# A change to a kernel

A Trainium2 kernel in raw Bass. Each change is traced through the code before it is run; then its result is given, and at the end why.

## The inputs

From the reference program:

~~~python
kernel_name = 'mk_conv_preact_d2_conv_nchw512_r2_324dd7'
~~~

The reference program's inputs, by name, type and shape:

~~~text
x: float32 [4, 256, 32, 32]
L0_conv_h_qkv_w: float32 [256, 384]
L0_conv_h_proj_w: float32 [128, 128]
L0_conv_h_proj_b: float32 [128]
L0_conv_l_q_w: float32 [256, 128]
L0_conv_l_kv_w: float32 [256, 256]
L0_conv_l_proj_w: float32 [128, 128]
L0_conv_l_proj_b: float32 [128]
L1_conv_weight: float32 [256, 256, 3, 3]
L1_conv_bias: float32 [256]
L1_conv_mask_weight: float32 [256]
L1_conv_filter: float32 [256, 1]
~~~

## The kernel

This version passes the check below. Parts that the changes do not touch are left out, as marked.

~~~python
from contextlib import ExitStack
import concourse.bass as bass
from concourse import mybir
F32 = mybir.dt.float32
F32R = mybir.dt.float32r
I32 = mybir.dt.int32
ALU = mybir.AluOpType
ACT = mybir.ActivationFunctionType
AX_X = mybir.AxisListType.X
P = 128
B, C, H, W = 4, 256, 32, 32
KT = C // P
HW = H * W
WS = 2
NW = WS * WS
HG, WG = H // WS, W // WS
G = HG * WG
HALF = 512
HEADS, HD = 4, 32
SCALE = HD ** -0.5
MT = G // P
LT = HEADS * MT
SC = 3 * HD
SM = SC + 2
NB = HW // P
TAPS = 9
POS = 4
ROWS = 3
WT = W // 2
RING = 3
GROUP = 8
EPS = 1e-5
ROUND = 12582912.0
MAGIC = 0x5F3759DF
IX_SUM = float(W * H * (H + 1) // 2)
LIN = 2.0 / (H - 1)
C_ID, C_GRP, C_HEAD, C_ONE = 0, P, 2 * P, 2 * P + HD
C_IX = C_ONE + HD
C_POS = C_IX + H
C_ALL = C_POS + H
SEL_COLS = NW * P
WQ, WK, WV, WLQ, WLK, WLV = (P * i for i in range(6))
WCOLS = 6 * P
SPLITS = (slice(WLQ, WLK), slice(WLK, WCOLS), slice(WQ, WLQ))
LA_SLOT = (0, 1, 2, 0, 1, 2, 0, 1)
ST_SLOT = (0, 1, 0, 1, 1, 0, 2, 1)
PB_SLOT = (0, 1, 0, 2)
V_SUM, V_DIFF, V_LEFT, V_RIGHT = range(POS)
EVENTS = KT * POS
POS_MM = KT * ROWS * 3
OUT_MM = POS * POS_MM
CONV_MM = KT * OUT_MM
ROW_ORDER = ((0, -1, 1), (-1, 1, 0))
LAST_ORDER = tuple((o, pos) for phase in range(2) for o in range(KT) for pos in range(2 * phase, 2 * phase + 2))
LAST_STORE = [max(LAST_ORDER.index((o, pos)) for pos in range(POS)) + 1 for o in range(KT)]
RAW_TAPS = TAPS * C
EARLY = 8
REST = (4, 3, 5, 3, 4, 8)
FRONT = (0, 0, 0, 0, 8, 5, 5, 5, 5, 5, 6, 10, 23)
WARM = (5, 0, 0, 0, 0, 0, 6, 1, 2, 4, 4)
N_GN, N_MASK, N_SOFT, N_POOL, N_BLOCKS, N_FOLD = 20, 17, 7, 4, 3, 4
GN_SENT, SOFT_READ = 4, 2
def wait_count(eng, sem, n):
    if not (isinstance(n, int) and n <= 0):
        eng.wait_ge(sem, n)
class Chain:
    def __init__(self, eng, sem, length, image):
        self.eng, self.sem, self.base, self.length, self.n = eng, sem, image * length, length, 0
    def __call__(self, ins):
        self.n += 1
        ins.then_inc(self.sem, 1)
        if self.n < self.length:
            self.eng.wait_ge(self.sem, self.base + self.n)
def build(nc, x, wqkv, whp, wlp, bh, bl, cw, cb, mw, filt, consts, selectors, out):
    with ExitStack() as ctx:
        def sb(name, shape, dt=F32):
            return ctx.enter_context(nc.sbuf_tensor(name, shape, dt))
        def sem(name):
            return ctx.enter_context(nc.semaphore(name))
        xy = sb("xy", [P, RING * KT * HW])
        cst = sb("cst", [P, C_ALL])
        sel = sb("sel", [P, NW, P], F32R)
        w_hi = sb("w_hi", [P, KT, WCOLS], F32R)
        w_lo = sb("w_lo", [P, KT, WCOLS], F32R)
# ... lines 85 to 90 left out
        xn = sb("xn", [P, KT, HW])
        p_w = sb("p_w", [P, HW], F32R)
        pool_hi, pool_lo = [p_w[:, i * KT * G:(i + 1) * KT * G].rearrange("p (k g) -> p k g", k=KT) for i in range(2)]
        q_w = sb("q_w", [P, HW])
        k_w = sb("k_w", [P, HW])
        v_w = sb("v_w", [P, HW])
        qs = sb("qs", [P, HEADS, HW], F32R)
        ks = sb("ks", [P, HEADS, G], F32R)
        lv = sb("lv", [P, MT, P])
        probs_at = nc.sbuf_base
        probs = sb("probs", [P, LT, HW])
        qk = probs[:, LT - NW:LT, :]
        xn_hi, xn_lo = [nc.alloc_sbuf_tensor_at(name, [P, KT, HW], F32R, offset=probs_at + (LT - NW + i * KT) * HW * 4)
# ... lines 104 to 123 left out
        mv = [sb(f"mv{i}", [P, KT, 2]) for i in range(2)]
# ... lines 125 to 129 left out
        cps = ctx.enter_context(nc.psum_tensor("cps", [P, 2, HALF], F32))
        slot = [ctx.enter_context(nc.psum_tensor(f"slot{i}", [P, 2, HALF], F32)) for i in range(3)]
# ... lines 132 to 140 left out
        gn_c = [sem("gn1_c"), sem("gn2_c")]
# ... lines 142 to 159 left out
        pb_pe, pv_ready = sem("pb_pe"), sem("pv_ready")
        pv_pool, pv_dve = sem("pv_pool"), sem("pv_dve")
        st_pe, st_exp = sem("st_pe"), sem("st_exp")
# ... lines 163 to 170 left out
        def img(b, k, lo=0, n=HW):
            at = (b % RING) * KT * HW + k * HW + lo
            return xy[:, at:at + n]
        def run(step):
            for b in range(B):
                step(b, b == 0, b == B - 1)
        @block.sync
        def _(sp):
            def load(b):
                for k in range(KT):
                    sp.dma_start(img(b, k), x[b, k]).then_inc(x_in[b] if b else x_in[0][k], 16)
            load(0)
            sp.dma_start(cst[:], consts).then_inc(cst_in, 16)
            for c0, src in zip((WQ, WLQ, WLK), wqkv):
                for k in range(KT):
# ... lines 186 to 189 left out
            def store(b, o):
                sp.wait_ge(conv_out, b * EVENTS + (LAST_STORE[o] if b == B - 1 else (o + 1) * POS))
                sp.dma_start(out[b, o], img(b, o)).then_inc(out_done, 16)
            def stack(b):
                def queries(part, parts, half, done):
                    n = slice(half * HALF, (half + 1) * HALF)
                    sp.dma_start(qs[HD * part:HD * (part + 1), :, n].bitcast(F32),
                                 parts[:, n].bitcast(F32)).then_inc(done, 16)
                def keys(part, parts):
                    sp.dma_start(ks[HD * part:HD * (part + 1)].bitcast(F32), parts.bitcast(F32)).then_inc(stacked, 16)
                sp.wait_ge(lq_act, b + 1)
                queries(0, lq_hi, 0, stacked)
# ... lines 202 to 211 left out
            def stack_maxima(b):
                sp.wait_ge(lm_dve, (b + 1) * 2)
                for i, t in enumerate((lm_hi, lm_lo)):
                    sp.dma_start(qs[SC + i:SC + i + 1].bitcast(F32), t.bitcast(F32)).then_inc(max_stacked, 16)
            def step(b, first, last):
                if not first:
                    store(b - 1, 0)
                if not last:
                    stack(b + 1)
                    stack_maxima(b + 1)
                if not first:
                    store(b - 1, 1)
                if b + RING - 1 < B and not first:
                    sp.wait_ge(out_done, b * KT * 16)
                    load(b + RING - 1)
# ... lines 227 to 236 left out
        CONST_LOADS = 8 * 16
        STACK, STACK_LATE, MAX_STACK = 6 * 16, 3 * 16, 2 * 16
        @block.gpsimd
        def _(pool):
            def mask_sum_of(k):
                nc.gpsimd.tensor_tensor(mask[:, k].rearrange("p (h w) -> p h w", h=H),
                                        rw[:, k, 0].unsqueeze(2).to_broadcast([P, H, W]),
                                        rw[:, k, 1].unsqueeze(1).to_broadcast([P, H, W]),
                                        ALU.add).then_inc(msum, 1)
            def mask_sum(b, pooled):
                pool.wait_ge(mask_c, (b + 1) * N_MASK)
                pool.wait_ge(pool_c, pooled * N_POOL)
                for k in range(KT):
                    mask_sum_of(k)
            def products(b):
                for j in range(NW):
                    nc.gpsimd.tensor_tensor(
                        qk[:, j].rearrange("p (n w) -> p n w", n=NW),
                        q_w[:].rearrange("p (n w) -> p n w", n=NW),
                        k_w[:, j * G:(j + 1) * G].unsqueeze(1).to_broadcast([P, NW, G]),
                        ALU.mult).then_inc(prod_ready, 1)
# ... lines 258 to 260 left out
                def link(ins, wait):
                    ins.then_inc(cw_split, 1)
                    if wait:
                        pool.wait_ge(cw_split, done + wait)
                def high(pos, tap):
                    return nc.gpsimd.tensor_scalar(cw_hi[:, k, pos], taps[:, tap], 1.0, 0.0, ALU.mult, ALU.add)
                def low(pos, tap):
                    return nc.gpsimd.tensor_tensor(cw_lo[:, k, pos], taps[:, tap], cw_hi[:, k, pos].bitcast(F32),
                                                   ALU.subtract)
# ... lines 270 to 284 left out
            def step(b, first, last):
                pool.wait_ge(proj_pe, b * 5 + 5)
                pool.wait_ge(qkv_sb, b * 3 + 2)
                wait_count(pool, mask_c, b * N_MASK)
                products(b)
                if first:
                    conv_weights(0, 1)
                    conv_weights(1, 0)
                    conv_weights(1, 1)
                else:
                    mask_sum(b - 1, b + 1)
                    pool.wait_ge(pv_ready, b * NW + 2)
                    nc.gpsimd.tensor_tensor(pv[0], pv[0], pv[1], ALU.add).then_inc(pv_pool, 1)
            nc.gpsimd.memset(l_max[:], 0.0).then_inc(zeroed, 1)
            pool.wait_ge(w_split, 1)
            for i, cols in enumerate(SPLITS):
                if i == 1:
                    pool.wait_ge(gn_c[0], N_GN)
                nc.gpsimd.tensor_tensor(w_lo[:, :, cols], raw_w[:, :, cols], w_hi[:, :, cols].bitcast(F32),
                                        ALU.subtract).then_inc(w_split, 1)
# ... lines 305 to 313 left out
        def _(act):
            def scaled(b, k, t):
                src = img(b, k).rearrange("p (hg a wg b) -> p a b hg wg", hg=HG, a=WS, wg=WG, b=WS)
                dst = t[:, k].rearrange("p (a b hg wg) -> p a b hg wg", a=WS, b=WS, hg=HG)
                for a in range(WS):
                    last = nc.scalar.activation(dst[:, a], src[:, a], ACT.Identity,
                                                bias=gn[0][:, 6, k:k + 1], scale=gn[0][:, 5, k:k + 1])
                return last
            def normalise_first():
                act.wait_ge(gn_c[0], N_GN)
                for k in range(KT):
                    scaled(0, k, xn_hi).then_inc(xhi_ready, 1)
            def normalise(b):
                act.wait_ge(gn_c[0], (b + 1) * N_GN)
                act.wait_ge(xlo_ready, b * KT)
                act.wait_ge(pool_c, b * N_POOL)
                act.wait_ge(pv_dve, b * 2)
                for k in range(KT):
                    scaled(b, k, xn).then_inc(xn_ready, 1)
                act.wait_ge(lpv_pe, b)
                for k in range(KT):
                    act.wait_ge(xn_ready, b * KT + k + 1)
                    nc.scalar.copy(xn_hi[:, k], xn[:, k]).then_inc(xhi_ready, 1)
            def projections(b, first):
                wait_count(act, lpv_pe, b)
                act.wait_ge(proj_pe, b * 5 + 1)
                nc.scalar.copy(lq_hi, flat[0]).then_inc(lq_act, 1)
                act.wait_ge(proj_pe, b * 5 + 2)
                if first:
                    act.wait_ge(w_split, 1 + len(SPLITS))
                nc.scalar.copy(lk_hi, slot[1][:, 0, 0:G]).then_inc(lk_act, 1)
                nc.scalar.activation(lv[:].rearrange("p a b -> p (a b)"), slot[1][:, 1, 0:MT * P], ACT.Copy,
                                     scale=1.0 / NW).then_inc(lk_act, 1)
                wait_count(act, y_ready, b * KT)
                for i, (src, dst) in enumerate(((flat[2], q_w), (flat[0], k_w), (flat_cps if first else flat[1], v_w))):
                    act.wait_ge(proj_pe, b * 5 + i + 3)
                    nc.scalar.copy(dst[:], src).then_inc(qkv_sb, 1)
            def normalise_y_of(b, k):
                nc.scalar.activation(xn[:, k], img(b, k), ACT.Identity, bias=gn[1][:, 6, k:k + 1],
                                     scale=gn[1][:, 5, k:k + 1]).then_inc(yn_ready, 1)
            def normalise_y(b, normalised):
                act.wait_ge(gn_c[1], (b + 1) * N_GN)
                act.wait_ge(xlo_ready, normalised * KT)
                act.wait_ge(pool_c, normalised * N_POOL)
                for k in range(KT):
                    normalise_y_of(b, k)
            def rectify(b, k):
                act.wait_ge(masked, b * KT + k + 1)
                nc.scalar.activation(xn[:, k], mask[:, k], ACT.Relu).then_inc(relu, 1)
            def conv_high(b, phase):
                wait_count(act, conv_pe, (b - 1) * EVENTS + POS + 2 * (phase + 1))
                for k in range(KT):
                    act.wait_ge(v_f32, b * POS + phase * KT + k + 1)
                    conv_high_of(k, phase)
            def conv_high_of(k, phase):
                nc.scalar.copy(v_hi[:, k, 2 * phase:2 * phase + 2].rearrange("p a b -> p (a b)"),
                               mask[:, k]).then_inc(v_act, 1)
            def exp_scores(b, tiles):
                for i in tiles:
                    act.wait_ge(st_pe, b * LT + i + 1)
                    nc.scalar.activation(probs[:, i], flat[ST_SLOT[i]], ACT.Exp, scale=SCALE / NW)\
                        .then_inc(st_exp, 1)
            def step(b, first, last):
                if first:
                    act.wait_ge(w_in, 3 * KT * 16)
                    nc.scalar.copy(w_hi[:], raw_w).then_inc(w_split, 1)
                    normalise_first()
                projections(b, first)
                if not first:
                    normalise_y(b - 1, b + 1)
                    rectify(b - 1, 0)
                act.wait_ge(ssum_pe, b + 1)
                nc.scalar.copy(q_w[:], flat_cps if first else flat[0]).then_inc(ssum_sb, 1)
                if not first:
                    rectify(b - 1, 1)
                act.wait_ge(soft_c, b * N_SOFT + SOFT_READ)
                nc.scalar.activation(s_exp, s_exp, ACT.Exp, scale=SCALE).then_inc(sexp, 1)
                if not first:
                    conv_high(b - 1, 0)
                exp_scores(b, range(2))
                if not first:
                    conv_high(b - 1, 1)
                exp_scores(b, range(2, LT - NW))
                act.wait_ge(pt_pe, b + 1)
                nc.scalar.copy(p_w[:], flat[2]).then_inc(pt_act, 1)
                exp_scores(b, range(LT - NW, LT))
                if not last:
                    normalise(b + 1)
            run(step)
            for k in range(KT):
                act.wait_ge(gn_last[k], N_GN)
                normalise_y_of(B - 1, k)
            for k in range(KT):
                rectify(B - 1, k)
                for phase in range(2):
                    act.wait_ge(conv_pe, (B - 2) * EVENTS + POS + 2 * (phase + 1))
                    act.wait_ge(v_f32, (B - 1) * POS + k * 2 + phase + 1)
                    conv_high_of(k, phase)
        def last_bank(o, pos):
            return ((slot[0], slot[1]), (cps, slot[2]))[o][pos // 2][:, pos % 2]
        @block.vector
        def _(dve):
            class Statistics:
                def __init__(self, b, i, tiles=range(KT), done=None, sums=None, to=2):
                    self.b, self.i, self.tiles = b, i, tiles
                    self.at = slice(tiles[0], tiles[-1] + 1)
                    self.link = Chain(dve, gn_c[i], N_GN, b) if done is None else Chain(dve, done, N_GN, 0)
                    self.sums, self.sums_of = (gn_pe[i], b + 1) if sums is None else (sums, 1)
                    self.to = to
                def of_channels(self):
                    link, s, m, g, at = self.link, st[self.i], mv[self.i], gn[self.i], self.at
                    for k in self.tiles:
                        if self.b == 0 and self.i == 0:
                            dve.wait_ge(x_in[0][k], 16)
                        for half in range(2):
                            last = nc.vector.bn_stats(s[:, k, half], img(self.b, k, half * HALF, HALF))
                    link(last)
                    nc.vector.memset(g[:, 7, at], 0.0)
# ... lines 432 to 435 left out
                    link(nc.vector.tensor_tensor(m[:, at, 1], m[:, at, 1], g[:, 2, at], ALU.add))
                def of_groups(self):
                    dve.wait_ge(self.sums, self.sums_of)
                    n = len(self.tiles)
                    src = slot[self.to][:, 0, 0:2 * n].rearrange("p (k s) -> p s k", s=2)
                    self.link(nc.vector.tensor_copy(gn[self.i][:, 0:2, self.at], src))
                def scale_and_bias(self):
                    link, g = self.link, gn[self.i][:, :, self.at]
                    link(nc.vector.tensor_tensor(g[:, 2], g[:, 0], g[:, 0], ALU.mult))
                    link(nc.vector.scalar_tensor_tensor(g[:, 3], g[:, 1], EPS, g[:, 2], ALU.add, ALU.subtract))
                    link(nc.vector.tensor_scalar(g[:, 4], g[:, 3], -0.5, None, ALU.mult))
                    link(nc.vector.tensor_scalar(g[:, 7].bitcast(I32), g[:, 3].bitcast(I32), 1, None,
                                                 ALU.logical_shift_right))
                    link(nc.vector.tensor_scalar(g[:, 5].bitcast(I32), g[:, 7].bitcast(I32), -1.0, float(MAGIC),
                                                 ALU.mult, ALU.add))
                    for _ in range(3):
                        link(nc.vector.tensor_tensor(g[:, 7], g[:, 5], g[:, 5], ALU.mult))
                        link(nc.vector.tensor_tensor(g[:, 7], g[:, 7], g[:, 4], ALU.mult))
                        link(nc.vector.scalar_tensor_tensor(g[:, 5], g[:, 7], 1.5, g[:, 5], ALU.add, ALU.mult))
                    link(nc.vector.scalar_tensor_tensor(g[:, 6], g[:, 0], -1.0, g[:, 5], ALU.mult, ALU.mult))
                    assert link.n == N_GN
            def split_input(b, tiles=range(KT)):
                wait_count(dve, proj_pe, b * 5)
                for k in tiles:
                    dve.wait_ge(xhi_ready, b * KT + k + 1)
                    dve.wait_ge(xn_ready, b * KT + k + 1)
                    nc.vector.tensor_tensor(xn_lo[:, k], xn[:, k], xn_hi[:, k].bitcast(F32),
                                            ALU.subtract).then_inc(xlo_ready, 1)
            def pooling(b):
                link = Chain(dve, pool_c, N_POOL, b)
                link(nc.vector.tensor_tensor(pool_t, xn[:, :, 0:2 * G], xn[:, :, 2 * G:4 * G], ALU.add))
                link(nc.vector.tensor_tensor(pool_s, pool_t[:, :, 0:G], pool_t[:, :, G:2 * G], ALU.add))
                link(nc.vector.tensor_copy(pool_hi[:], pool_s))
                link(nc.vector.tensor_tensor(pool_lo[:], pool_s, pool_hi[:].bitcast(F32), ALU.subtract))
# ... lines 470 to 520 left out
            def masked_image(b, k):
                dve.wait_ge(msum, b * KT + k + 1)
                dve.wait_ge(yn_ready, b * KT + k + 1)
                nc.vector.scalar_tensor_tensor(mask[:, k], mask[:, k], -1.0, xn[:, k], ALU.max,
                                               ALU.mult).then_inc(masked, 1)
            def made(b, k, phase):
                return b * POS + (k * 2 + phase if b == B - 1 else phase * KT + k)
# ... lines 528 to 544 left out
            def conv_low(b, k, phase):
                dve.wait_ge(v_act, made(b, k, phase) + 1)
                part = slice(2 * phase, 2 * phase + 2)
                nc.vector.tensor_tensor(v_lo[:, k, part].rearrange("p a b -> p (a b)"), mask[:, k],
                                        v_hi[:, k, part].rearrange("p a b -> p (a b)").bitcast(F32),
                                        ALU.subtract).then_inc(v_dve, 1)
            def query_lo(b):
                dve.wait_ge(lq_act, b + 1)
                nc.vector.tensor_tensor(lq_lo, flat[0], lq_hi.bitcast(F32), ALU.subtract).then_inc(lq_dve, 1)
            def key_lo(b):
                dve.wait_ge(lk_act, b * 2 + 2)
                nc.vector.tensor_tensor(lk_lo, slot[1][:, 0, 0:G], lk_hi.bitcast(F32), ALU.subtract).then_inc(lk_dve, 1)
            def maxima(b, blocks):
                for n in blocks:
                    dve.wait_ge(la_pe, b * NB + n + 1)
                    nc.vector.tensor_reduce(l_max[:, bass.ds(n, HEADS, step=NB)],
                                            flat[LA_SLOT[n]].rearrange("p (h m) -> p h m", h=HEADS), AX_X, ALU.max,
                                            negate=True).then_inc(la_max, 1)
            def maxima_parts(b):
                dve.wait_ge(lmt_pe, b + 1)
                rows = slot[2][0:NB * HEADS, 0, 0:P]
                nc.vector.tensor_copy(lm_hi, rows).then_inc(lm_dve, 1)
                dve.wait_ge(lm_dve, b * 2 + 1)
                nc.vector.tensor_tensor(lm_lo, rows, lm_hi.bitcast(F32), ALU.subtract).then_inc(lm_dve, 1)
            def window_softmax(b):
# ... lines 570 to 580 left out
                link(nc.vector.tensor_tensor(e, e, s_hi, ALU.subtract))
            def conv_result(b, events):
                for e in events:
                    o, pos = divmod(e, POS)
                    dve.wait_ge(conv_pe, b * EVENTS + e + 1)
                    if pos >= 2:
                        dve.wait_ge(conv_out, b * EVENTS + o * POS + (V_DIFF, V_SUM)[pos - 2] + 1)
                    y = img(b, o).rearrange("p (m two) -> p two m", two=2)[:, (1, 0, 0, 1)[pos]]
                    if pos < 2:
                        ins = nc.vector.scalar_tensor_tensor(y, cps[:, pos], cbias[:, o:o + 1], y, ALU.add, ALU.add)
                    else:
                        ins = nc.vector.scalar_tensor_tensor(y, cps[:, pos - 2], (1.0, -1.0)[pos - 2], y, ALU.mult,
                                                             ALU.add)
                    ins.then_inc(conv_out, 1)
            def residual(b, k, s):
                dve.wait_ge(out_pe, b * 2 + k + 1)
                y = img(b, k).rearrange("p (hg a wg b) -> p a b hg wg", hg=HG, a=WS, wg=WG, b=WS)
                for n in range(NW):
                    dst = y[:, n // WS, n % WS]
                    last = nc.vector.scalar_tensor_tensor(
                        dst, flat[s][:, n * G:(n + 1) * G].rearrange("p (hg wg) -> p hg wg", hg=HG),
                        bias[:, k:k + 1], dst, ALU.add, ALU.add)
                last.then_inc(y_ready, 1)
            def carry():
                nc.vector.memset(idle[:], 0.0)
            def masks(b):
                dve.wait_ge(y_ready, (b + 1) * KT)
                carry()
                stats = Statistics(b, 1)
                stats.of_channels()
                line_sums(b)
                stats.of_groups()
                stats.scale_and_bias()
            def front(b, older=None, first=False):
                def older_result(e):
                    if older is not None:
                        conv_result(older, (POS + e,))
                query_lo(b)
                key_lo(b)
# ... lines 620 to 622 left out
                maxima(b, range(6))
                older_result(V_SUM)
                maxima(b, range(6, NB))
                maxima_parts(b)
                older_result(V_DIFF)
                if not first:
                    for k in range(KT):
                        masked_image(b - 1, k)
                    conv_tiles(b - 1, 0, 0)
                window_softmax(b)
                if not first:
                    conv_tiles(b - 1, 1, 0)
                older_result(V_LEFT)
                if not first:
                    for k in range(KT):
                        conv_low(b - 1, k, 0)
                    for k in range(KT):
                        conv_tiles(b - 1, k, 1)
                older_result(V_RIGHT)
                if not first:
                    for k in range(KT):
                        conv_low(b - 1, k, 1)
            def step(b, first, last):
                late = b + 1 == RING
                stats = Statistics(b + 1, 0)
                def next_statistics():
                    if not last:
                        dve.wait_ge(x_in[b + 1], KT * 16)
                        stats.of_channels()
                if not late:
                    next_statistics()
                for j in range(NW):
                    if j == 2:
                        if not first:
                            conv_result(b - 1, (V_SUM,))
                        if late:
                            next_statistics()
                        if not last:
                            stats.of_groups()
                    dve.wait_ge(pb_pe, b * NW + j + 1)
                    nc.vector.tensor_tensor(
                        pv[j].rearrange("p (n w) -> p n w", n=NW),
                        flat[PB_SLOT[j]].rearrange("p (n w) -> p n w", n=NW),
                        v_w[:, j * G:(j + 1) * G].unsqueeze(1).to_broadcast([P, NW, G]),
                        ALU.mult).then_inc(pv_ready, 1)
                dve.wait_ge(pv_ready, (b + 1) * NW)
                if first:
                    nc.vector.tensor_tensor(pv[0], pv[0], pv[1], ALU.add).then_inc(pv_pool, 1)
                nc.vector.tensor_tensor(pv[2], pv[2], pv[3], ALU.add).then_inc(pv_dve, 1)
                dve.wait_ge(pv_dve, b * 2 + 1)
                dve.wait_ge(pv_pool, b + 1)
                nc.vector.tensor_tensor(q_w[:], pv[0], pv[2], ALU.add).then_inc(pv_dve, 1)
                if not last:
                    stats.scale_and_bias()
                if not first:
                    conv_result(b - 1, (V_DIFF,))
                link = Chain(dve, blocks_c, N_BLOCKS, b)
                blocks = v_w[:].rearrange("p (n c) -> p n c", c=HD)
                inv = s_den[:].rearrange("p n h -> p (n h)")
                if last:
                    residual(b, 0, 1)
                    dve.wait_ge(y_ready, B * KT - 1)
                    half[0].of_channels()
                for i in range(2):
                    h = slice(i * HALF, (i + 1) * HALF)
                    dve.wait_ge(lden_pe, b * 2 + i + 1)
                    ins = nc.vector.transpose(v_w[:, h], flat[2][:, h])
                link(ins)
                link(nc.vector.reciprocal(inv, blocks[:, :, 0]))
                link(nc.vector.transpose(blocks, inv.unsqueeze(2).to_broadcast([P, HW // HD, HD])))
                if not last:
                    residual(b, 0, 1)
                dve.wait_ge(blocks_c, (b + 1) * N_BLOCKS)
                dve.wait_ge(lpv_pe, b + 1)
                nc.vector.tensor_tensor(k_w[:], flat[0], v_w[:], ALU.mult).then_inc(lnorm, 1)
                if last:
                    half[0].of_groups()
                    half[0].scale_and_bias()
                    residual(b, 1, 2)
                    last_front()
                    return
                split_input(b + 1)
                residual(b, 1, 2)
                pooling(b + 1)
                if not first:
                    conv_result(b - 1, (V_LEFT, V_RIGHT))
                front(b + 1, None if first else b - 1)
            half = [Statistics(B - 1, 1, range(k, k + 1), gn_last[k], gn_last_pe[k], k + 1) for k in range(KT)]
            def last_front():
                b, older = B - 1, B - 2
                dve.wait_ge(y_ready, B * KT)
                half[1].of_channels()
                conv_result(older, (V_LEFT, V_RIGHT))
                line_sums(b, slice(0, 1), mask_last[0])
                mask_parts(b, slice(0, 1), mask_last[0])
                conv_result(older, (POS + V_SUM,))
                half[1].of_groups()
                half[1].scale_and_bias()
                masked_image(b, 0)
                conv_result(older, (POS + V_DIFF,))
                conv_tiles(b, 0, 0)
                line_sums(b, slice(1, 2), mask_last[1])
                conv_low(b, 0, 0)
                conv_tiles(b, 0, 1)
                conv_result(older, (POS + V_LEFT, POS + V_RIGHT))
                conv_low(b, 0, 1)
                mask_parts(b, slice(1, 2), mask_last[1])
# ... lines 730 to 753 left out
            stats.scale_and_bias()
            dve.wait_ge(gn_c[0], N_GN)
            for k in range(KT):
                src = img(0, k).rearrange("p (hg a wg b) -> p a b hg wg", hg=HG, a=WS, wg=WG, b=WS)
# ... lines 758 to 764 left out
            dve.wait_ge(c_in, CONST_LOADS)
            nc.vector.tensor_copy(sel[:].rearrange("p a b -> p (a b)"), raw_sel).then_inc(w_ready, 1)
            nc.vector.memset(ks[SC:SM].bitcast(F32), 1.0).then_inc(ones, 1)
            nc.vector.scalar_tensor_tensor(mwf[:, 2], mwf[:, 1], 1.0, mwf[:, 0], ALU.is_equal,
                                           ALU.mult).then_inc(w_ready, 1)
# ... lines 770 to 776 left out
        def _(pe):
            def mm(dst, lhsT, rhs, start, stop):
                return nc.tensor.matmul(dst, lhsT, rhs, start=start, stop=stop)
            def split_mm(dst, lhsT, rhs, start=True, stop=True):
                mm(dst, lhsT[0], rhs[0], start, False)
                mm(dst, lhsT[0], rhs[1], False, False)
                return mm(dst, lhsT[1], rhs[0], False, stop)
            def halves(i):
                return slice(i * HALF, (i + 1) * HALF)
            class Convolution:
                def __init__(self, b, at=0):
                    self.b, self.at = b, at
                def more(self, n):
                    b = self.b
                    for i in range(self.at, min(self.at + n, CONV_MM)):
                        o, m = divmod(i, OUT_MM)
                        pos, m = divmod(m, POS_MM)
                        k, m = divmod(m, POS_MM // KT)
                        row, part = divmod(m, 3)
                        dy = ROW_ORDER[k][row]
                        begin, end = m == 0 and k == 0, m == POS_MM // KT - 1 and k == KT - 1
                        if m == 0 and o == 0 and pos in (V_SUM, V_LEFT):
                            pe.wait_ge(v_act, b * POS + pos + k + 1)
                            pe.wait_ge(v_dve, b * POS + pos + k + 1)
                        if begin:
                            wait_count(pe, conv_out, b * EVENTS + o * POS + pos - 1)
                        y0, y1 = max(0, -dy), min(H, H - dy)
                        ins = nc.tensor.matmul(cps[:, pos % 2, y0 * WT:y1 * WT],
                                               (cw_hi, cw_hi, cw_lo)[part][:, k, pos, dy + 1, o * P:(o + 1) * P],
                                               (v_hi, v_lo, v_hi)[part][:, k, pos, (y0 + dy) * WT:(y1 + dy) * WT],
                                               start=begin and pos < 2, stop=end, skip_group_check=pos >= 2)
                        if end:
                            ins.then_inc(conv_pe, 1)
                    self.at += n
            def keep_warm(n):
                for _ in range(n):
                    mm(cps[:, 0, 0:C_ALL], cst[:, C_ID:C_ID + P], cst[:, 0:C_ALL], True, True)
            class NoConvolution:
                at = 0
                def more(self, n):
                    pass
            def group_means(b, i):
                pe.wait_ge(gn_c[i], b * N_GN + GN_SENT)
                mm(slot[2][:, 0, 0:2 * KT], cst[:, C_GRP:C_GRP + P], mv[i][:].rearrange("p k s -> p (k s)"),
                   True, True).then_inc(gn_pe[i], 1)
            def group_means_of(k):
                pe.wait_ge(gn_last[k], GN_SENT)
                mm(slot[k + 1][:, 0, 0:2], cst[:, C_GRP:C_GRP + P], mv[1][:, k], True, True).then_inc(gn_last_pe[k], 1)
            def last_convolution(k):
                done = (B - 1) * EVENTS
                for i, (o, pos) in enumerate(LAST_ORDER):
                    if i % POS == 0:
                        pe.wait_ge(v_act, (B - 1) * POS + k * 2 + pos // 2 + 1)
                        pe.wait_ge(v_dve, (B - 1) * POS + k * 2 + pos // 2 + 1)
                    if k == 0 and (o, pos) == (1, V_SUM):
                        pe.wait_ge(conv_out, done)
                    if k == 0 and pos == V_LEFT:
                        pe.wait_ge(gn_last[o], GN_SENT + 1)
                    for m in range(POS_MM // KT):
                        row, part = divmod(m, 3)
                        dy = ROW_ORDER[k][row]
                        y0, y1 = max(0, -dy), min(H, H - dy)
                        ins = nc.tensor.matmul(last_bank(o, pos)[:, y0 * WT:y1 * WT],
                                               (cw_hi, cw_hi, cw_lo)[part][:, k, pos, dy + 1, o * P:(o + 1) * P],
                                               (v_hi, v_lo, v_hi)[part][:, k, pos, (y0 + dy) * WT:(y1 + dy) * WT],
                                               start=k == 0 and m == 0, stop=k == KT - 1 and m == POS_MM // KT - 1)
                    if k == KT - 1:
                        ins.then_inc(conv_pe, 1)
            def project(to, c0, tile_ready=lambda k: None):
                for k in range(KT):
                    tile_ready(k)
                    for i in range(2):
                        last = split_mm(to[:, i], (w_hi[:, k, c0:c0 + P], w_lo[:, k, c0:c0 + P]),
                                        (xn_hi[:, k, halves(i)], xn_lo[:, k, halves(i)]), k == 0, k == KT - 1)
                last.then_inc(proj_pe, 1)
            def pooled_scores(b, i):
                h, t = divmod(i, MT)
                for half in range(2):
                    last = mm(slot[ST_SLOT[i]][:, half], ks[0:SM, h, t * P:(t + 1) * P], qs[0:SM, h, halves(half)],
                              True, True)
                last.then_inc(st_pe, 1)
            def by_head(s, lhsT, ready):
                for half in range(2):
                    for t in range(MT):
                        for h in range(HEADS):
                            last = mm(slot[s][HD * h:HD * (h + 1), half], lhsT(t, h), probs[:, h * MT + t, halves(half)],
                                      t == 0, t == MT - 1)
                    if ready is lden_pe or half == 1:
                        last.then_inc(ready, 1)
            def window_scores(b, to):
                for j in range(NW):
                    pe.wait_ge(prod_ready, b * NW + j + 1)
                    for half in range(2):
                        ins = mm(to[HD * j:HD * (j + 1), half], cst[:, C_HEAD:C_HEAD + HD], qk[:, j, halves(half)],
                                 True, True)
                ins.then_inc(ssum_pe, 1)
            def front(b, conv, first=False):
                starting = not first and isinstance(conv, NoConvolution)
                def tile_ready(k):
                    pe.wait_ge(xhi_ready, b * KT + k + 1)
                    pe.wait_ge(xlo_ready, b * KT + k + 1)
                project(slot[0], WLQ, tile_ready)
                if starting:
                    keep_warm(WARM[10])
# ... lines 881 to 885 left out
                for k in range(KT):
                    split_mm(slot[1][:, 0, 0:G], (w_hi[:, k, WLK:WLK + P], w_lo[:, k, WLK:WLK + P]),
                             (pool_hi[:, k], pool_lo[:, k]), k == 0, k == KT - 1)
                for t in range(MT):
                    m = slice(t * P, (t + 1) * P)
                    for k in range(KT):
                        ins = split_mm(slot[1][:, 1, m], (pool_hi[:, k, m], pool_lo[:, k, m]),
                                       (w_hi[:, k, WLV:WLV + P], w_lo[:, k, WLV:WLV + P]), k == 0, k == KT - 1)
                ins.then_inc(proj_pe, 1)
                if first:
                    pe.wait_ge(w_split, 4)
                else:
                    pe.wait_ge(y_ready, b * KT)
                project(slot[2], WQ)
# ... lines 900 to 911 left out
                for n in range(NB):
# ... lines 913 to 915 left out
                    elif n == 1:
                        if first:
                            pe.wait_ge(lk_act, 2)
                            pe.wait_ge(lk_dve, 1)
                        else:
                            pe.wait_ge(qkv_sb, b * 3 + 3)
                    elif n == 2:
                        if not first:
                            pe.wait_ge(gn_c[1], (b - 1) * N_GN + GN_SENT + 1)
                    else:
                        pe.wait_ge(la_max, b * NB + n - 2)
                    if n == NB // 2:
                        pe.wait_ge(stacked_late, (b + 1) * STACK_LATE)
                    for h in range(HEADS):
                        ins = mm(flat[LA_SLOT[n]][:, h * G:(h + 1) * G], qs[0:SC, h, n * P:(n + 1) * P], ks[0:SC, h],
                                 True, True)
                    ins.then_inc(la_pe, 1)
                    conv.more(FRONT[2 + n])
                    if starting:
                        keep_warm(WARM[1 + n])
                pe.wait_ge(la_max, (b + 1) * NB)
                if first:
                    pe.wait_ge(zeroed, 1)
                nc.tensor.transpose(slot[2][:, 0, 0:P], l_max[:], cst[:, C_ID:C_ID + P]).then_inc(lmt_pe, 1)
                conv.more(FRONT[10])
                if first:
                    pe.wait_ge(qkv_sb, 3)
                window_scores(b, cps if first else slot[0])
                conv.more(FRONT[11])
                pe.wait_ge(ssum_sb, b + 1)
                pe.wait_ge(lm_dve, (b + 1) * 2)
                for n in range(NB):
                    ins = nc.tensor.transpose(slot[2][:, n // 4, (n % 4) * P:(n % 4 + 1) * P],
                                              q_w[:, n * P:(n + 1) * P], cst[:, C_ID:C_ID + P])
                ins.then_inc(stok_pe, 1)
                if first:
                    pe.wait_ge(ones, 1)
                pe.wait_ge(max_stacked, (b + 1) * MAX_STACK)
                for i in range(2):
                    pooled_scores(b, i)
                conv.more(FRONT[12])
                if not first:
                    Convolution(b - 1).more(EARLY)
            def rest(b, first, last):
                conv = NoConvolution() if first else Convolution(b - 1, EARLY)
                conv.more(REST[0])
                for i in range(2, LT - NW):
                    pe.wait_ge(st_exp, b * LT + i - 1)
                    pooled_scores(b, i)
                    conv.more(REST[1])
                pe.wait_ge(soft_c, (b + 1) * N_SOFT)
                for n in range(NB):
                    ins = nc.tensor.transpose(slot[2][:, n // 4, (n % 4) * P:(n % 4 + 1) * P],
                                              s_soft[:, n].rearrange("p j h -> p (j h)"), cst[:, C_ID:C_ID + P])
                ins.then_inc(pt_pe, 1)
                conv.more(REST[2])
                pe.wait_ge(pt_act, b + 1)
                for j in range(NW):
                    if j < 2:
                        pe.wait_ge(st_exp, b * LT + j + 3)
                    elif j == 2:
                        if not last:
                            group_means(b + 1, 0)
                        pe.wait_ge(pv_ready, b * NW + 1)
                    elif not last:
                        pe.wait_ge(gn_c[0], (b + 1) * N_GN + GN_SENT + 1)
                    for half in range(2):
                        ins = mm(slot[PB_SLOT[j]][:, half], sel[:, j], p_w[:, halves(half)], True, True)
                    ins.then_inc(pb_pe, 1)
                    conv.more(REST[3])
                for i in range(LT - NW, LT):
                    if i < LT - 1:
                        pe.wait_ge(pv_ready, b * NW + i - 2)
                    else:
                        pe.wait_ge(st_exp, b * LT + 5)
                    pooled_scores(b, i)
                    conv.more(REST[4])
                def window_out():
                    pe.wait_ge(pv_dve, (b + 1) * 2)
                    for half in range(2):
                        ins = mm(slot[1][:, half], w_out[:, 0], q_w[:, halves(half)], True, True)
                    ins.then_inc(out_pe, 1)
                pe.wait_ge(st_exp, (b + 1) * LT)
                if last:
                    window_out()
                by_head(2, lambda t, h: cst[:, C_ONE:C_ONE + HD], lden_pe)
                if not last:
                    window_out()
                by_head(0, lambda t, h: lv[:, t, HD * h:HD * (h + 1)], lpv_pe)
                if last:
                    pe.wait_ge(y_ready, B * KT - 1)
                    group_means_of(0)
                conv.more(REST[5])
                if first:
                    keep_warm(WARM[9])
                pe.wait_ge(lnorm, b + 1)
                for half in range(2):
                    ins = mm(slot[2][:, half], w_out[:, 1], k_w[:, halves(half)], True, True)
                ins.then_inc(out_pe, 1)
                conv.more(OUT_MM - conv.at)
                return conv
            def step(b, first, last):
                conv = rest(b, first, last)
                if first:
                    pe.wait_ge(cw_ready, 2 * KT)
                if not last:
                    front(b + 1, conv)
                else:
                    conv.more(POS_MM)
                    pe.wait_ge(y_ready, B * KT)
                    group_means_of(1)
                    conv.more(OUT_MM)
            pe.wait_ge(cst_in, 16)
            group_means(0, 0)
            keep_warm(WARM[0])
            pe.wait_ge(w_split, 2)
            pe.wait_ge(gn_c[0], N_GN)
            front(0, NoConvolution(), first=True)
            run(step)
            for k in range(KT):
                last_convolution(k)
def constants():
# ... lines 1038 to 1040 left out
    c[:, C_ID:C_ID + P] = np.eye(P)
    c[:, C_GRP:C_GRP + P] = (p[:, None] // GROUP == p[None] // GROUP) / GROUP
    for h in range(HEADS):
        c[:, C_HEAD + h] = p // HD == h
# ... lines 1045 to 1051 left out
def kernel(x, L0_conv_h_qkv_w, L0_conv_h_proj_w, L0_conv_h_proj_b, L0_conv_l_q_w, L0_conv_l_kv_w, L0_conv_l_proj_w,
# ... lines 1053 to 1070 left out
    t = {n: nc.dram_tensor(n, a.shape, F32, kind="ExternalInput").ap() for n, a in arrays.items()}
    out = nc.dram_tensor("out", (B, KT, P, HW), F32, kind="ExternalOutput").ap()
# ... lines 1073 to 1077 left out
~~~

## The check

Each version is built for the chip and then run in the instruction-level simulator with its race detector on. The run must end, and the outputs must be finite and agree with the reference within bounds. A version can fail by a data race, a semaphore race, a deadlock, NaN or inf, wrong values, a read of memory that it has not written, or a refusal by the build. The simulator fills memory that was never written with NaN and refuses most reads of bytes that still belong to an earlier tile.

## Change 1, to the kernel above

~~~diff
--- before.py
+++ after.py
@@ -43,8 +43,6 @@
 WCOLS = 6 * P
 SPLITS = (slice(WLQ, WLK), slice(WLK, WCOLS), slice(WQ, WLQ))
 LA_SLOT = (0, 1, 2, 0, 1, 2, 0, 1)
-ST_SLOT = (0, 1, 0, 1, 1, 0, 2, 1)
-PB_SLOT = (0, 1, 0, 2)
 V_SUM, V_DIFF, V_LEFT, V_RIGHT = range(POS)
 EVENTS = KT * POS
 POS_MM = KT * ROWS * 3
@@ -55,7 +53,7 @@
 LAST_STORE = [max(LAST_ORDER.index((o, pos)) for pos in range(POS)) + 1 for o in range(KT)]
 RAW_TAPS = TAPS * C
 EARLY = 8
-REST = (4, 3, 5, 3, 4, 8)
+REST = (4, 2, 1, 30)
 FRONT = (0, 0, 0, 0, 8, 5, 5, 5, 5, 5, 6, 10, 23)
 WARM = (5, 0, 0, 0, 0, 0, 6, 1, 2, 4, 4)
 N_GN, N_MASK, N_SOFT, N_POOL, N_BLOCKS, N_FOLD = 20, 17, 7, 4, 3, 4
@@ -371,7 +369,7 @@
             def exp_scores(b, tiles):
                 for i in tiles:
                     act.wait_ge(st_pe, b * LT + i + 1)
-                    nc.scalar.activation(probs[:, i], flat[ST_SLOT[i]], ACT.Exp, scale=SCALE / NW)\
+                    nc.scalar.activation(probs[:, i], flat[i % 2], ACT.Exp, scale=SCALE / NW)\
                         .then_inc(st_exp, 1)
             def step(b, first, last):
                 if first:
@@ -393,10 +391,10 @@
                 exp_scores(b, range(2))
                 if not first:
                     conv_high(b - 1, 1)
-                exp_scores(b, range(2, LT - NW))
+                exp_scores(b, (2,))
                 act.wait_ge(pt_pe, b + 1)
                 nc.scalar.copy(p_w[:], flat[2]).then_inc(pt_act, 1)
-                exp_scores(b, range(LT - NW, LT))
+                exp_scores(b, range(3, LT))
                 if not last:
                     normalise(b + 1)
             run(step)
@@ -644,7 +642,7 @@
                         conv_low(b - 1, k, 1)
             def step(b, first, last):
                 late = b + 1 == RING
-                stats = Statistics(b + 1, 0)
+                stats = Statistics(b + 1, 0, to=1)
                 def next_statistics():
                     if not last:
                         dve.wait_ge(x_in[b + 1], KT * 16)
@@ -652,17 +650,10 @@
                 if not late:
                     next_statistics()
                 for j in range(NW):
-                    if j == 2:
-                        if not first:
-                            conv_result(b - 1, (V_SUM,))
-                        if late:
-                            next_statistics()
-                        if not last:
-                            stats.of_groups()
                     dve.wait_ge(pb_pe, b * NW + j + 1)
                     nc.vector.tensor_tensor(
                         pv[j].rearrange("p (n w) -> p n w", n=NW),
-                        flat[PB_SLOT[j]].rearrange("p (n w) -> p n w", n=NW),
+                        flat[2].rearrange("p (n w) -> p n w", n=NW),
                         v_w[:, j * G:(j + 1) * G].unsqueeze(1).to_broadcast([P, NW, G]),
                         ALU.mult).then_inc(pv_ready, 1)
                 dve.wait_ge(pv_ready, (b + 1) * NW)
@@ -672,10 +663,13 @@
                 dve.wait_ge(pv_dve, b * 2 + 1)
                 dve.wait_ge(pv_pool, b + 1)
                 nc.vector.tensor_tensor(q_w[:], pv[0], pv[2], ALU.add).then_inc(pv_dve, 1)
+                if not first:
+                    conv_result(b - 1, (V_SUM,))
+                if late:
+                    next_statistics()
                 if not last:
+                    stats.of_groups()
                     stats.scale_and_bias()
-                if not first:
-                    conv_result(b - 1, (V_DIFF,))
                 link = Chain(dve, blocks_c, N_BLOCKS, b)
                 blocks = v_w[:].rearrange("p (n c) -> p n c", c=HD)
                 inv = s_den[:].rearrange("p n h -> p (n h)")
@@ -695,6 +689,8 @@
                 dve.wait_ge(blocks_c, (b + 1) * N_BLOCKS)
                 dve.wait_ge(lpv_pe, b + 1)
                 nc.vector.tensor_tensor(k_w[:], flat[0], v_w[:], ALU.mult).then_inc(lnorm, 1)
+                if not first:
+                    conv_result(b - 1, (V_DIFF,))
                 if last:
                     half[0].of_groups()
                     half[0].scale_and_bias()
@@ -817,7 +813,7 @@
                     pass
             def group_means(b, i):
                 pe.wait_ge(gn_c[i], b * N_GN + GN_SENT)
-                mm(slot[2][:, 0, 0:2 * KT], cst[:, C_GRP:C_GRP + P], mv[i][:].rearrange("p k s -> p (k s)"),
+                mm(slot[1 if b and i == 0 else 2][:, 0, 0:2 * KT], cst[:, C_GRP:C_GRP + P], mv[i][:].rearrange("p k s -> p (k s)"),
                    True, True).then_inc(gn_pe[i], 1)
             def group_means_of(k):
                 pe.wait_ge(gn_last[k], GN_SENT)
@@ -852,7 +848,7 @@
             def pooled_scores(b, i):
                 h, t = divmod(i, MT)
                 for half in range(2):
-                    last = mm(slot[ST_SLOT[i]][:, half], ks[0:SM, h, t * P:(t + 1) * P], qs[0:SM, h, halves(half)],
+                    last = mm(slot[i % 2][:, half], ks[0:SM, h, t * P:(t + 1) * P], qs[0:SM, h, halves(half)],
                               True, True)
                 last.then_inc(st_pe, 1)
             def by_head(s, lhsT, ready):
@@ -958,46 +954,42 @@
                     Convolution(b - 1).more(EARLY)
             def rest(b, first, last):
                 conv = NoConvolution() if first else Convolution(b - 1, EARLY)
-                conv.more(REST[0])
-                for i in range(2, LT - NW):
+                def scores(i):
                     pe.wait_ge(st_exp, b * LT + i - 1)
                     pooled_scores(b, i)
-                    conv.more(REST[1])
+                def values(j):
+                    wait_count(pe, pv_ready, b * NW + j if j else 0)
+                    for half in range(2):
+                        ins = mm(slot[2][:, half], sel[:, j], p_w[:, halves(half)], True, True)
+                    ins.then_inc(pb_pe, 1)
                 pe.wait_ge(soft_c, (b + 1) * N_SOFT)
                 for n in range(NB):
                     ins = nc.tensor.transpose(slot[2][:, n // 4, (n % 4) * P:(n % 4 + 1) * P],
                                               s_soft[:, n].rearrange("p j h -> p (j h)"), cst[:, C_ID:C_ID + P])
                 ins.then_inc(pt_pe, 1)
-                conv.more(REST[2])
+                conv.more(REST[0])
+                scores(2)
+                conv.more(REST[1])
                 pe.wait_ge(pt_act, b + 1)
-                for j in range(NW):
-                    if j < 2:
-                        pe.wait_ge(st_exp, b * LT + j + 3)
-                    elif j == 2:
-                        if not last:
-                            group_means(b + 1, 0)
-                        pe.wait_ge(pv_ready, b * NW + 1)
-                    elif not last:
-                        pe.wait_ge(gn_c[0], (b + 1) * N_GN + GN_SENT + 1)
-                    for half in range(2):
-                        ins = mm(slot[PB_SLOT[j]][:, half], sel[:, j], p_w[:, halves(half)], True, True)
-                    ins.then_inc(pb_pe, 1)
-                    conv.more(REST[3])
-                for i in range(LT - NW, LT):
-                    if i < LT - 1:
-                        pe.wait_ge(pv_ready, b * NW + i - 2)
-                    else:
-                        pe.wait_ge(st_exp, b * LT + 5)
-                    pooled_scores(b, i)
-                    conv.more(REST[4])
+                for i in range(3, LT):
+                    if i - 3 < NW:
+                        values(i - 3)
+                    conv.more(REST[2])
+                    scores(i)
+                    conv.more(REST[2])
                 def window_out():
                     pe.wait_ge(pv_dve, (b + 1) * 2)
+                    if not last:
+                        pe.wait_ge(gn_c[0], (b + 1) * N_GN + GN_SENT + 1)
                     for half in range(2):
                         ins = mm(slot[1][:, half], w_out[:, 0], q_w[:, halves(half)], True, True)
                     ins.then_inc(out_pe, 1)
                 pe.wait_ge(st_exp, (b + 1) * LT)
                 if last:
                     window_out()
+                else:
+                    group_means(b + 1, 0)
+                pe.wait_ge(pv_ready, (b + 1) * NW)
                 by_head(2, lambda t, h: cst[:, C_ONE:C_ONE + HD], lden_pe)
                 if not last:
                     window_out()
@@ -1005,7 +997,7 @@
                 if last:
                     pe.wait_ge(y_ready, B * KT - 1)
                     group_means_of(0)
-                conv.more(REST[5])
+                conv.more(REST[3])
                 if first:
                     keep_warm(WARM[9])
                 pe.wait_ge(lnorm, b + 1)
~~~

### Trace

1. Hunks in order.
 - `ST_SLOT` and `PB_SLOT` go; `REST` becomes (4, 2, 1, 30).
 - ACT `exp_scores` reads `flat[i % 2]`; tile 3 moves behind the `p_w` copy.
 - DVE `stats` for image b+1 uses `to=1`, reading slot[1].
 - The products read `flat[2]`. V_SUM, late statistics and `of_groups` move behind the `q_w` add, V_DIFF behind the `k_w` product.
 - `group_means` for i=0, b>0 writes slot[1] bank 0.
 - `pooled_scores` writes slot[i % 2].
 - `rest` is rebuilt: softmax transposes first, values in slot[2] interleaved with scores in slots 0/1, then group means, denominators, `window_out`.

2. Names. LT = 8, NW = 4. `rest` uses REST[0] to REST[3], which exist. Printed lines use neither removed tuple. Left-out lines cannot be checked for them.

3. Do scores overwrite unread scores? `scores(i)` waits `st_exp` ≥ 8b+i-1, so exponentials 0..i-2 are complete. i=2 waits 8b+1, freeing slot 0; i=3 waits 8b+2, freeing slot 1; i=7 waits 8b+6, so tile 5 has left slot 1. ACT reads `flat[i % 2]` after `st_pe` ≥ 8b+i+1. Tiles 0 and 1 from `front` use slots 0 and 1, as the old tuple did. Writer and reader agree.

4. Slot 2 at the start of `rest`. The transposes follow `soft_c` ≥ 7(b+1), the end of the softmax chain. `front` had left the token transposes in slot 2, which the chain consumes (part of `window_softmax` is left out, but this wait also guarded the old transposes). ACT copies `flat[2]` after `pt_pe` and raises `pt_act`. PE waits for that before `values(0)`, so the missing `pv_ready` wait at j=0 does no harm.

5. Slot 2 through the products. `values(1)` waits `pv_ready` ≥ 4b+1, `values(2)` 4b+2, `values(3)` 4b+3. DVE product j waits `pb_pe` ≥ 4b+j+1 and raises `pv_ready` on completion. Trips i=3..6 issue the four values; i=7 issues none. Product 3 reads slot 2 last, and PE waits `pv_ready` ≥ 4(b+1) before `by_head(2)`. No bank is written while DVE reads it.

6. Removed waits: `st_exp` 8b+3 and 8b+4 guarded values in slot 0. Values no longer touch slots 0 or 1. `pv_ready` waits before late scores guarded slots shared with values, no longer shared either. Could earlier `pv` writes hit aliased memory? The allocation of `pv` is left out. If it overlies `xn` or `mask`, the convolution's readers include DVE `conv_tiles` and `conv_low`, earlier in order, and ACT `conv_high`, whose `v_act` count DVE waits on in `conv_low`. `conv_tiles` and `conv_high` are complete through waits independent of the removed ones.

7. `probs` aliasing. Tiles 4..7 overlie `qk`, `xn_hi`, `xn_lo`. ACT writes them after `ssum_pe` and `pt_pe`, when PE has finished reading products and projections. Tile 3 lies before that area.

8. ACT/PE cycle? PE: transposes, score 2 (needs exp 0), wait `pt_act`. ACT: exp 0, 1, `conv_high(b-1, 1)`, exp 2, wait `pt_pe`, copy. `pt_pe` does not need the copy. `conv_high` phase 1 needs `conv_pe` of image b-2, finished in `front` (FRONT sums to 72 from its at=0 start there), and `v_f32`, from DVE `front`. Softmax needs `sexp`, which ACT issues before exp 0. The order is acyclic.

9. Convolution counts. POS_MM = 18, OUT_MM = 72. Start 8, +4 = 12, +2 = 14, then two per trip: i=3 reaches 16, i=4 reaches 18 (V_SUM finished), i=5 20, i=7 24. After `by_head(0)`, +30 = 54. That finishes V_DIFF at 36 and V_LEFT at 54. V_LEFT begins at 36 and waits `conv_out` for V_SUM, which DVE handles before `of_groups`. V_RIGHT begins at 54, in `conv.more(OUT_MM - conv.at)`, after `lnorm`. Its wait for V_DIFF is met by DVE right after `lnorm`, and `conv_pe` for V_DIFF precedes PE's `lnorm` wait. No cycle.

10. Are the accumulating cps banks safe? V_LEFT adds onto cps bank 0 without a start; V_SUM must be read first, and the `conv_out` ≥ +1 wait gives that. V_RIGHT on bank 1 waits +2. DVE reading bank 1 for V_DIFF may overlap PE on bank 0 only. The Trainium skill's PSUM page says different banks run clean. The image counter still rises V_SUM, V_DIFF, V_LEFT, V_RIGHT.

11. Group means in slot 1. Before writing, PE waits `st_exp` ≥ 8(b+1), so exp 7 has read slot 1. It also waits `gn_c[0]` ≥ 20(b+1)+4. DVE `of_groups` waits `gn_pe[0]` ≥ b+2 and copies slot[1]; image 0 remains in slot 2 on both sides if the initial object has the default `to` (its creation is left out). `masks` keeps slot 2 for i=1. `window_out` waits `gn_c[0]` ≥ 20(b+1)+5, the copy's increment, before overwriting slot 1.

12. Late trip, b=2. DVE finishes products, the adds and V_SUM of image 1, waits `x_in[3]`, then computes channels. PE waits at `group_means(3, 0)` for those. DVE needs only all `pb_pe`, `pv_pool` and V_SUM, all issued by then. Load 3 waits `out_done` 32, image 0's stores, whose results come in DVE `front(2)`. It resolves. For b=0, channel statistics precede the products, and V_SUM is skipped.

13. Last trip, b=3. No group means of input; `window_out` waits `pv_dve` ≥ 8 after all exps. DVE residual 0 reads slot 1, then half[0] channels; PE `group_means_of(0)` waits `y_ready` ≥ 7 and reuses slot 1. V_DIFF sits between `k_w` and half[0] groups; its matmuls come in `more(30)` right after the group matmul. DVE does not block PE.

14. DVE neighbours. The moved V_SUM and V_DIFF touch image b-1, residual touches image b; ring slots differ. `gn[0]` is rewritten only after ACT's image-b reads, seen through `xn_ready` in `split_input`. Chain length stays 20. `by_head(0)` overwrites slot 0 after exp 6, covered by the full `st_exp` wait.

15. Weighing: no slot, count or cycle fails in the printed lines. The riskiest new access is the group-mean matmul into slot[1] between exp 7 and `window_out`; `pe.wait_ge(st_exp, (b + 1) * LT)` and the wait on `GN_SENT + 1` close it. Remaining doubt is in the left-out allocations. The forecast is a pass.

Verdict before the run: it passes the check (chance of passing: 90 in 100).

### Result

The version passed the check. It also gave the right result on a Trainium2 chip.

## Why change 1 passed

A near version deadlocked:

~~~text
DeadlockException: Deadlock detected!
simulate(): machine quiescent with 21 timeline(s) still parked — deadlock:
  core 0 I-1458: parked on SemWait { wait: SyncWait { sync_type: semaphore, id: 172, ant_name: Some("conv_pe"), wait_mode: sem_ge_imm, wait_value: Some(18), wait_reg: None }, receive_overhead_ns: 7 }
  core 0 I-154: parked on SemWait { wait: SyncWait { sync_type: semaphore, id: 173, ant_name: Some("conv_out"), wait_mode: sem_ge_imm, wait_value: Some(20), wait_reg: None }, receive_overhead_ns: 0 }
[cut]
~~~

From that version to this one:

~~~diff
--- before.py
+++ after.py
@@ -671,6 +671,4 @@
                     stats.of_groups()
                     stats.scale_and_bias()
-                if not first:
-                    conv_result(b - 1, (V_DIFF,))
                 link = Chain(dve, blocks_c, N_BLOCKS, b)
                 blocks = v_w[:].rearrange("p (n c) -> p n c", c=HD)
@@ -692,4 +690,6 @@
                 dve.wait_ge(lpv_pe, b + 1)
                 nc.vector.tensor_tensor(k_w[:], flat[0], v_w[:], ALU.mult).then_inc(lnorm, 1)
+                if not first:
+                    conv_result(b - 1, (V_DIFF,))
                 if last:
                     half[0].of_groups()
~~~

The tight place is the last step, b = 3, where DVE must collect `V_DIFF` of image 2. `POS_MM` is 18, so that event is complete at matmul 36. Before the tail PE issues 8 + 4 + 2 + 5·2 = 24 matmuls. The next ones, `conv.more(REST[3])` with 30, stand behind `pe.wait_ge(y_ready, B * KT - 1)`, a wait for 7 that `residual(b, 0, 1)` on DVE must meet.

Here `conv_result(b - 1, (V_DIFF,))` stands after the `k_w` product, so DVE runs the residual and `half[0].of_channels()` first. PE then passes the `y_ready` wait and the `gn_last[0]` wait in `group_means_of(0)`, and reaches 54.

In the near version the collection stood ahead of the residual. DVE waits `conv_pe` ≥ 2·8 + 1 + 1 = 18, exactly the parked value, while PE likely sits at `y_ready` (its line is cut). `conv_out` ≥ 20 is SP's `store(2, 0)`, 2·8 + 4, a follower. Steps 1 and 2 have no such `y_ready` wait before `more(30)`.

The old kernel collected early too, but its `REST` had issued 8 + 4 + 6 + 5 + 12 + 16 = 51 matmuls before that wait. The rule, that a wait needs a producer not itself queued behind it, comes from the code's program order; the message shows the breach.

The trace in hindsight. The forecast was right. Step 13 decided it, with the count in step 9.
- Step 6, "guarded values in slot 0": only the wait for 8b+3 did; the wait for 8b+4 guarded value 1 in slot 1, after tile 3. Values now use neither slot, so the conclusion stands.
- Step 8, "from its at=0 start there": that convolution enters `front` at 72, and the 72 of `FRONT` takes it to 144. The conclusion stands.
- Step 12, "whose results come in DVE `front(2)`": only output tile 1's do; tile 0's four are collected in the body of step 1.
- Step 13, "its matmuls come in `more(30)`": six of the 18 come earlier (18 to 24), twelve there.
- Step 14, "seen through `xn_ready`": for image 0, `normalise_first` raises `xhi_ready`.

Steps 4, 6 and 11 lean on left-out lines. The simulator pass settles those doubts for the simulator; the chip gave the right result.

To carry over. When a change thins the matmuls interleaved before a wait, recount at each consumer, the last trip separately, how many are issued before the producer's next blocking wait, and check that the consumer does not stand ahead of what releases it.
